# First version of a four-layer graph network kernel: dense masked attention in a runtime loop, a graph-attention layer and MLPs, with hand-written semaphores

A Trainium2 kernel in raw Bass, reviewed for correctness before it was run.

## The reference

~~~python
import numpy as np
import jax
import jax.numpy as jnp
def _softmax(x, axis=-1):
    return jax.nn.softmax(x, axis=axis)
def _gelu(x):
    return jax.nn.gelu(x, approximate=True)
def _silu(x):
    return jax.nn.silu(x)
def _sigmoid(x):
    return jax.nn.sigmoid(x)
def _layernorm(x, axis=-1, eps=1e-5):
    m = jnp.mean(x, axis=axis, keepdims=True)
    v = jnp.var(x, axis=axis, keepdims=True)
    return (x - m) / jnp.sqrt(v + eps)
def _scatter_add(tgt, idx, src, axis=0):
    return tgt.at[idx].add(src)
def _segment_sum(src, seg, n):
    return jax.ops.segment_sum(src, seg, n)
kernel_name = 'mk_adj_seq_d4_adj_256_c9ed00'
def setup_inputs(seed: int = 0):
    np.random.seed(seed)
    _w = jnp.asarray
    def _rec_inputs():
        import jax
        import jax.numpy as jnp
        _gk = jax.random.key(seed)
        x = -0.000929 + 1 * jax.random.normal(jax.random.fold_in(_gk, 1), (3327, 256), jnp.float32)
        _a = jax.random.bernoulli(jax.random.fold_in(_gk, 2), 0.00240457, (3327, 3327))
        _a = jnp.logical_or(_a, jnp.eye(3327, dtype=bool))
        adj = _a.astype(jnp.int32)
        return x, adj
    x, adj = _rec_inputs()
    def _L0_gnn_setup():
        import jax, jax.numpy as jnp
        import numpy as np
        DIM = 256
        HEADS = 8
        DIM_FF = 1024
        N = 4096
        HEAD_DIM = DIM // HEADS
        SCALE = HEAD_DIM ** (-0.5)
        def layer_norm(x, gamma, beta, eps=1e-05):
            mu = jnp.mean(x, axis=-1, keepdims=True)
            var = jnp.var(x, axis=-1, keepdims=True)
            return (x - mu) * jax.lax.rsqrt(var + eps) * gamma + beta
        key = jax.random.key(seed)
        ks = jax.random.split(key, 8)
        x = jax.random.normal(ks[0], (N, DIM), dtype=jnp.float32)
        adj = jax.random.randint(ks[1], (N, N), 0, 2, dtype=jnp.int32)
        adj = adj.at[jnp.arange(N), jnp.arange(N)].set(1)
        s = 1.0 / np.sqrt(DIM)
        w_qkv = jax.random.normal(ks[2], (DIM, 3 * DIM), dtype=jnp.float32) * s
        w_proj = jax.random.normal(ks[3], (DIM, DIM), dtype=jnp.float32) * s
        b_proj = jnp.zeros((DIM,), jnp.float32)
        w1 = jax.random.normal(ks[4], (DIM, DIM_FF), dtype=jnp.float32) * s
        b1 = jnp.zeros((DIM_FF,), jnp.float32)
        w2 = jax.random.normal(ks[5], (DIM_FF, DIM), dtype=jnp.float32) / np.sqrt(DIM_FF)
        b2 = jnp.zeros((DIM,), jnp.float32)
        g1 = jnp.ones((DIM,), jnp.float32)
        be1 = jnp.zeros((DIM,), jnp.float32)
        g2 = jnp.ones((DIM,), jnp.float32)
        be2 = jnp.zeros((DIM,), jnp.float32)
        return {'x': x, 'adj': adj, 'w_qkv': w_qkv, 'w_proj': w_proj, 'b_proj': b_proj, 'w1': w1, 'b1': b1, 'w2': w2, 'b2': b2, 'g1': g1, 'be1': be1, 'g2': g2, 'be2': be2}
    _L0_gnn_all = _L0_gnn_setup()
    _L0_gnn_in = {k: v for k, v in _L0_gnn_all.items() if k in ('w_qkv', 'w_proj', 'b_proj', 'w1', 'b1', 'w2', 'b2', 'g1', 'be1', 'g2', 'be2', )}
    del _L0_gnn_all
    def _L1_gnn_setup():
        import jax, jax.numpy as jnp
        import numpy as np
        N = 8192
        F = 256
        H = 64
        NEG = -9000000000000000.0
        EPS = 1e-05
        key = jax.random.key(seed)
        ks = jax.random.split(key, 6)
        x = jax.random.normal(ks[0], (N, F), jnp.float32)
        adj = jax.random.randint(ks[1], (N, N), 0, 2, jnp.int32)
        Wt = jax.random.normal(ks[2], (H, F), jnp.float32) * (1.0 / np.sqrt(F))
        bt = jnp.zeros((H,), jnp.float32)
        Wa = jax.random.normal(ks[3], (1, H), jnp.float32) * (1.0 / np.sqrt(H))
        ba = jnp.zeros((1,), jnp.float32)
        Wp = jax.random.normal(ks[4], (F, H), jnp.float32) * (1.0 / np.sqrt(H))
        bp = jnp.zeros((F,), jnp.float32)
        gamma = jnp.ones((F,), jnp.float32)
        beta = jnp.zeros((F,), jnp.float32)
        return dict(x=x, adj=adj, Wt=Wt, bt=bt, Wa=Wa, ba=ba, Wp=Wp, bp=bp, gamma=gamma, beta=beta)
    _L1_gnn_all = _L1_gnn_setup()
    _L1_gnn_in = {k: v for k, v in _L1_gnn_all.items() if k in ('Wt', 'bt', 'Wa', 'ba', 'Wp', 'bp', 'gamma', 'beta', )}
    del _L1_gnn_all
    def _L2_gnn_setup():
        import jax, jax.numpy as jnp
        import numpy as np
        DIM = 256
        HEADS = 8
        DIM_FF = 1024
        N = 4096
        HEAD_DIM = DIM // HEADS
        SCALE = HEAD_DIM ** (-0.5)
        def layer_norm(x, gamma, beta, eps=1e-05):
            mu = jnp.mean(x, axis=-1, keepdims=True)
            var = jnp.var(x, axis=-1, keepdims=True)
            return (x - mu) * jax.lax.rsqrt(var + eps) * gamma + beta
        key = jax.random.key(seed)
        ks = jax.random.split(key, 8)
        x = jax.random.normal(ks[0], (N, DIM), dtype=jnp.float32)
        adj = jax.random.randint(ks[1], (N, N), 0, 2, dtype=jnp.int32)
        adj = adj.at[jnp.arange(N), jnp.arange(N)].set(1)
        s = 1.0 / np.sqrt(DIM)
        w_qkv = jax.random.normal(ks[2], (DIM, 3 * DIM), dtype=jnp.float32) * s
        w_proj = jax.random.normal(ks[3], (DIM, DIM), dtype=jnp.float32) * s
        b_proj = jnp.zeros((DIM,), jnp.float32)
        w1 = jax.random.normal(ks[4], (DIM, DIM_FF), dtype=jnp.float32) * s
        b1 = jnp.zeros((DIM_FF,), jnp.float32)
        w2 = jax.random.normal(ks[5], (DIM_FF, DIM), dtype=jnp.float32) / np.sqrt(DIM_FF)
        b2 = jnp.zeros((DIM,), jnp.float32)
        g1 = jnp.ones((DIM,), jnp.float32)
        be1 = jnp.zeros((DIM,), jnp.float32)
        g2 = jnp.ones((DIM,), jnp.float32)
        be2 = jnp.zeros((DIM,), jnp.float32)
        return {'x': x, 'adj': adj, 'w_qkv': w_qkv, 'w_proj': w_proj, 'b_proj': b_proj, 'w1': w1, 'b1': b1, 'w2': w2, 'b2': b2, 'g1': g1, 'be1': be1, 'g2': g2, 'be2': be2}
    _L2_gnn_all = _L2_gnn_setup()
    _L2_gnn_in = {k: v for k, v in _L2_gnn_all.items() if k in ('w_qkv', 'w_proj', 'b_proj', 'w1', 'b1', 'w2', 'b2', 'g1', 'be1', 'g2', 'be2', )}
    del _L2_gnn_all
    def _L3_gnn_setup():
        import jax, jax.numpy as jnp
        import numpy as np
        DIM = 256
        HEADS = 8
        DIM_FF = 1024
        N = 4096
        HEAD_DIM = DIM // HEADS
        SCALE = HEAD_DIM ** (-0.5)
        def layer_norm(x, gamma, beta, eps=1e-05):
            mu = jnp.mean(x, axis=-1, keepdims=True)
            var = jnp.var(x, axis=-1, keepdims=True)
            return (x - mu) * jax.lax.rsqrt(var + eps) * gamma + beta
        key = jax.random.key(seed)
        ks = jax.random.split(key, 8)
        x = jax.random.normal(ks[0], (N, DIM), dtype=jnp.float32)
        adj = jax.random.randint(ks[1], (N, N), 0, 2, dtype=jnp.int32)
        adj = adj.at[jnp.arange(N), jnp.arange(N)].set(1)
        s = 1.0 / np.sqrt(DIM)
        w_qkv = jax.random.normal(ks[2], (DIM, 3 * DIM), dtype=jnp.float32) * s
        w_proj = jax.random.normal(ks[3], (DIM, DIM), dtype=jnp.float32) * s
        b_proj = jnp.zeros((DIM,), jnp.float32)
        w1 = jax.random.normal(ks[4], (DIM, DIM_FF), dtype=jnp.float32) * s
        b1 = jnp.zeros((DIM_FF,), jnp.float32)
        w2 = jax.random.normal(ks[5], (DIM_FF, DIM), dtype=jnp.float32) / np.sqrt(DIM_FF)
        b2 = jnp.zeros((DIM,), jnp.float32)
        g1 = jnp.ones((DIM,), jnp.float32)
        be1 = jnp.zeros((DIM,), jnp.float32)
        g2 = jnp.ones((DIM,), jnp.float32)
        be2 = jnp.zeros((DIM,), jnp.float32)
        return {'x': x, 'adj': adj, 'w_qkv': w_qkv, 'w_proj': w_proj, 'b_proj': b_proj, 'w1': w1, 'b1': b1, 'w2': w2, 'b2': b2, 'g1': g1, 'be1': be1, 'g2': g2, 'be2': be2}
    _L3_gnn_all = _L3_gnn_setup()
    _L3_gnn_in = {k: v for k, v in _L3_gnn_all.items() if k in ('w_qkv', 'w_proj', 'b_proj', 'w1', 'b1', 'w2', 'b2', 'g1', 'be1', 'g2', 'be2', )}
    del _L3_gnn_all
    return {
        "x": x,
        "adj": adj,
        "L0_gnn_w_qkv": _L0_gnn_in["w_qkv"],
        "L0_gnn_w_proj": _L0_gnn_in["w_proj"],
        "L0_gnn_b_proj": _L0_gnn_in["b_proj"],
        "L0_gnn_w1": _L0_gnn_in["w1"],
        "L0_gnn_b1": _L0_gnn_in["b1"],
        "L0_gnn_w2": _L0_gnn_in["w2"],
        "L0_gnn_b2": _L0_gnn_in["b2"],
        "L0_gnn_g1": _L0_gnn_in["g1"],
        "L0_gnn_be1": _L0_gnn_in["be1"],
        "L0_gnn_g2": _L0_gnn_in["g2"],
        "L0_gnn_be2": _L0_gnn_in["be2"],
        "L1_gnn_Wt": _L1_gnn_in["Wt"],
        "L1_gnn_bt": _L1_gnn_in["bt"],
        "L1_gnn_Wa": _L1_gnn_in["Wa"],
        "L1_gnn_ba": _L1_gnn_in["ba"],
        "L1_gnn_Wp": _L1_gnn_in["Wp"],
        "L1_gnn_bp": _L1_gnn_in["bp"],
        "L1_gnn_gamma": _L1_gnn_in["gamma"],
        "L1_gnn_beta": _L1_gnn_in["beta"],
        "L2_gnn_w_qkv": _L2_gnn_in["w_qkv"],
        "L2_gnn_w_proj": _L2_gnn_in["w_proj"],
        "L2_gnn_b_proj": _L2_gnn_in["b_proj"],
        "L2_gnn_w1": _L2_gnn_in["w1"],
        "L2_gnn_b1": _L2_gnn_in["b1"],
        "L2_gnn_w2": _L2_gnn_in["w2"],
        "L2_gnn_b2": _L2_gnn_in["b2"],
        "L2_gnn_g1": _L2_gnn_in["g1"],
        "L2_gnn_be1": _L2_gnn_in["be1"],
        "L2_gnn_g2": _L2_gnn_in["g2"],
        "L2_gnn_be2": _L2_gnn_in["be2"],
        "L3_gnn_w_qkv": _L3_gnn_in["w_qkv"],
        "L3_gnn_w_proj": _L3_gnn_in["w_proj"],
        "L3_gnn_b_proj": _L3_gnn_in["b_proj"],
        "L3_gnn_w1": _L3_gnn_in["w1"],
        "L3_gnn_b1": _L3_gnn_in["b1"],
        "L3_gnn_w2": _L3_gnn_in["w2"],
        "L3_gnn_b2": _L3_gnn_in["b2"],
        "L3_gnn_g1": _L3_gnn_in["g1"],
        "L3_gnn_be1": _L3_gnn_in["be1"],
        "L3_gnn_g2": _L3_gnn_in["g2"],
        "L3_gnn_be2": _L3_gnn_in["be2"],
    }
def reference(x, adj, L0_gnn_w_qkv, L0_gnn_w_proj, L0_gnn_b_proj, L0_gnn_w1, L0_gnn_b1, L0_gnn_w2, L0_gnn_b2, L0_gnn_g1, L0_gnn_be1, L0_gnn_g2, L0_gnn_be2, L1_gnn_Wt, L1_gnn_bt, L1_gnn_Wa, L1_gnn_ba, L1_gnn_Wp, L1_gnn_bp, L1_gnn_gamma, L1_gnn_beta, L2_gnn_w_qkv, L2_gnn_w_proj, L2_gnn_b_proj, L2_gnn_w1, L2_gnn_b1, L2_gnn_w2, L2_gnn_b2, L2_gnn_g1, L2_gnn_be1, L2_gnn_g2, L2_gnn_be2, L3_gnn_w_qkv, L3_gnn_w_proj, L3_gnn_b_proj, L3_gnn_w1, L3_gnn_b1, L3_gnn_w2, L3_gnn_b2, L3_gnn_g1, L3_gnn_be1, L3_gnn_g2, L3_gnn_be2):
    import jax
    import jax.numpy as jnp
    def _L0_gnn_ref(x, adj, w_qkv, w_proj, b_proj, w1, b1, w2, b2, g1, be1, g2, be2):
        import jax, jax.numpy as jnp
        import numpy as np
        DIM = 256
        HEADS = 8
        DIM_FF = 1024
        N = 4096
        HEAD_DIM = DIM // HEADS
        SCALE = HEAD_DIM ** (-0.5)
        def layer_norm(x, gamma, beta, eps=1e-05):
            mu = jnp.mean(x, axis=-1, keepdims=True)
            var = jnp.var(x, axis=-1, keepdims=True)
            return (x - mu) * jax.lax.rsqrt(var + eps) * gamma + beta
        n = x.shape[0]
        qkv = layer_norm(x, g1, be1) @ w_qkv
        qkv = qkv.reshape(n, 3, HEADS, HEAD_DIM)
        q, k, v = (qkv[:, 0], qkv[:, 1], qkv[:, 2])
        scores = jnp.einsum('nhd,mhd->hnm', q, k) * SCALE
        mask = (adj != 0)[None, :, :]
        scores = jnp.where(mask, scores, -jnp.inf)
        attn = jax.nn.softmax(scores, axis=-1)
        out = jnp.einsum('hnm,mhd->nhd', attn, v).reshape(n, DIM)
        x = x + out @ w_proj + b_proj
        h2 = layer_norm(x, g2, be2)
        ff = jax.nn.gelu(h2 @ w1 + b1) @ w2 + b2
        return x + ff
    def _L1_gnn_ref(x, adj, Wt, bt, Wa, ba, Wp, bp, gamma, beta):
        import jax, jax.numpy as jnp
        import numpy as np
        N = 8192
        F = 256
        H = 64
        NEG = -9000000000000000.0
        EPS = 1e-05
        h = x @ Wt.T + bt
        s = jax.nn.leaky_relu(h @ Wa.T + ba, negative_slope=0.2)
        scores = jnp.where(adj > 0, s, jnp.float32(NEG))
        w = jax.nn.softmax(scores, axis=1)
        neighbor = w @ h
        tf = neighbor @ Wp.T + bp
        y = x + tf
        mu = jnp.mean(y, axis=-1, keepdims=True)
        var = jnp.var(y, axis=-1, keepdims=True)
        return gamma * (y - mu) * jax.lax.rsqrt(var + EPS) + beta
    def _L2_gnn_ref(x, adj, w_qkv, w_proj, b_proj, w1, b1, w2, b2, g1, be1, g2, be2):
        import jax, jax.numpy as jnp
        import numpy as np
        DIM = 256
        HEADS = 8
        DIM_FF = 1024
        N = 4096
        HEAD_DIM = DIM // HEADS
        SCALE = HEAD_DIM ** (-0.5)
        def layer_norm(x, gamma, beta, eps=1e-05):
            mu = jnp.mean(x, axis=-1, keepdims=True)
            var = jnp.var(x, axis=-1, keepdims=True)
            return (x - mu) * jax.lax.rsqrt(var + eps) * gamma + beta
        n = x.shape[0]
        qkv = layer_norm(x, g1, be1) @ w_qkv
        qkv = qkv.reshape(n, 3, HEADS, HEAD_DIM)
        q, k, v = (qkv[:, 0], qkv[:, 1], qkv[:, 2])
        scores = jnp.einsum('nhd,mhd->hnm', q, k) * SCALE
        mask = (adj != 0)[None, :, :]
        scores = jnp.where(mask, scores, -jnp.inf)
        attn = jax.nn.softmax(scores, axis=-1)
        out = jnp.einsum('hnm,mhd->nhd', attn, v).reshape(n, DIM)
        x = x + out @ w_proj + b_proj
        h2 = layer_norm(x, g2, be2)
        ff = jax.nn.gelu(h2 @ w1 + b1) @ w2 + b2
        return x + ff
    def _L3_gnn_ref(x, adj, w_qkv, w_proj, b_proj, w1, b1, w2, b2, g1, be1, g2, be2):
        import jax, jax.numpy as jnp
        import numpy as np
        DIM = 256
        HEADS = 8
        DIM_FF = 1024
        N = 4096
        HEAD_DIM = DIM // HEADS
        SCALE = HEAD_DIM ** (-0.5)
        def layer_norm(x, gamma, beta, eps=1e-05):
            mu = jnp.mean(x, axis=-1, keepdims=True)
            var = jnp.var(x, axis=-1, keepdims=True)
            return (x - mu) * jax.lax.rsqrt(var + eps) * gamma + beta
        n = x.shape[0]
        qkv = layer_norm(x, g1, be1) @ w_qkv
        qkv = qkv.reshape(n, 3, HEADS, HEAD_DIM)
        q, k, v = (qkv[:, 0], qkv[:, 1], qkv[:, 2])
        scores = jnp.einsum('nhd,mhd->hnm', q, k) * SCALE
        mask = (adj != 0)[None, :, :]
        scores = jnp.where(mask, scores, -jnp.inf)
        attn = jax.nn.softmax(scores, axis=-1)
        out = jnp.einsum('hnm,mhd->nhd', attn, v).reshape(n, DIM)
        x = x + out @ w_proj + b_proj
        h2 = layer_norm(x, g2, be2)
        ff = jax.nn.gelu(h2 @ w1 + b1) @ w2 + b2
        return x + ff
    x = _L0_gnn_ref(x, adj, L0_gnn_w_qkv, L0_gnn_w_proj, L0_gnn_b_proj, L0_gnn_w1, L0_gnn_b1, L0_gnn_w2, L0_gnn_b2, L0_gnn_g1, L0_gnn_be1, L0_gnn_g2, L0_gnn_be2)
    x = _L1_gnn_ref(x, adj, L1_gnn_Wt, L1_gnn_bt, L1_gnn_Wa, L1_gnn_ba, L1_gnn_Wp, L1_gnn_bp, L1_gnn_gamma, L1_gnn_beta)
    x = _L2_gnn_ref(x, adj, L2_gnn_w_qkv, L2_gnn_w_proj, L2_gnn_b_proj, L2_gnn_w1, L2_gnn_b1, L2_gnn_w2, L2_gnn_b2, L2_gnn_g1, L2_gnn_be1, L2_gnn_g2, L2_gnn_be2)
    x = _L3_gnn_ref(x, adj, L3_gnn_w_qkv, L3_gnn_w_proj, L3_gnn_b_proj, L3_gnn_w1, L3_gnn_b1, L3_gnn_w2, L3_gnn_b2, L3_gnn_g1, L3_gnn_be1, L3_gnn_g2, L3_gnn_be2)
    return x
_drawn_inputs = setup_inputs
def setup_inputs(seed=0):
    import zlib
    import numpy as np
    out = dict(_drawn_inputs(seed))
    spreads = {'L0_gnn_b_proj': (0.0, 0.1),
     'L0_gnn_b1': (0.0, 0.1),
     'L0_gnn_b2': (0.0, 0.1),
     'L0_gnn_g1': (1.0, 0.2),
     'L0_gnn_be1': (0.0, 0.1),
     'L0_gnn_g2': (1.0, 0.2),
     'L0_gnn_be2': (0.0, 0.1),
     'L1_gnn_bt': (0.0, 0.1),
     'L1_gnn_bp': (0.0, 0.1),
     'L1_gnn_gamma': (1.0, 0.2),
     'L1_gnn_beta': (0.0, 0.1),
     'L2_gnn_b_proj': (0.0, 0.1),
     'L2_gnn_b1': (0.0, 0.1),
     'L2_gnn_b2': (0.0, 0.1),
     'L2_gnn_g1': (1.0, 0.2),
     'L2_gnn_be1': (0.0, 0.1),
     'L2_gnn_g2': (1.0, 0.2),
     'L2_gnn_be2': (0.0, 0.1),
     'L3_gnn_b_proj': (0.0, 0.1),
     'L3_gnn_b1': (0.0, 0.1),
     'L3_gnn_b2': (0.0, 0.1),
     'L3_gnn_g1': (1.0, 0.2),
     'L3_gnn_be1': (0.0, 0.1),
     'L3_gnn_g2': (1.0, 0.2),
     'L3_gnn_be2': (0.0, 0.27)}
    factors = {}
    for name, (base, spread) in spreads.items():
        noise = np.random.default_rng([zlib.crc32(name.encode()), seed]).standard_normal(out[name].shape)
        drawn = base * np.exp(spread * noise) if base else spread * noise
        out[name] = jnp.asarray(drawn.astype(out[name].dtype))
    for name, factor in factors.items():
        out[name] = (out[name] * factor).astype(out[name].dtype)
    return out
~~~

## The kernel

A first version; none has passed the check yet.

The kernel runs three transformer layers and one graph-attention layer over 3327 nodes, padded to 26 tiles of 128. Node features stay in SBUF, q is kept as three bf16 parts, and k and v go through DRAM. Attention is dense: for each group of four heads a runtime loop over query tiles forms all 3328 scores, adds the adjacency mask, takes the softmax and multiplies by v. The graph-attention layer sums neighbours by matmul with an fp8 transposed adjacency, and a small queue class emits each wait and increment.

~~~python
from contextlib import ExitStack
import numpy as np
import concourse.bass as bass
from concourse import mybir
ALU = mybir.AluOpType
ACT = mybir.ActivationFunctionType
F32 = mybir.dt.float32
BF16 = mybir.dt.bfloat16
F8 = mybir.dt.float8e4
I32 = mybir.dt.int32
U32 = mybir.dt.uint32
AX_X = mybir.AxisListType.X
RMAX = bass.bass_isa.ReduceOp.max
P = 128
HEADS = 8
GROUP = 4
EPS = 1e-5
NEG = -9e15
MASKED = -1e30
RSQRT_MAGIC = float(0x5F3759DF)
GELU_CUBE = 0.044715
GELU_SCALE = 0.7978845608028654
class Counter:
    def __init__(self, sem):
        self.sem, self.value = sem, 0
    def up(self, by):
        self.value += by
        return (self, self.value)
class Queues:
    def __init__(self, ends):
        self.ends = ends
        self.steps = {k: [] for k in ("sync", "pe", "dve", "act", "pool")}
    def put(self, engine, waits, make, counter=None, by=1):
        mark = counter.up(by) if counter is not None else None
        self.steps[engine].append(([w for w in waits if w is not None], make, counter, by))
        return mark
    def pe(self, make, *waits, end=True):
        return self.put("pe", waits, make, self.ends["pe"] if end else None)
    def dve(self, make, *waits):
        return self.put("dve", waits, make, self.ends["dve"])
    def act(self, make, *waits):
        return self.put("act", waits, make, self.ends["act"])
    def pool(self, make, *waits):
        return self.put("pool", waits, make, self.ends["pool"])
    def load(self, out, in_, landed, *waits, engine="sync"):
        return self.put(engine, waits, lambda e: e.dma_start(out, in_), landed, 16)
    def emit(self, block):
        for name, on in (("sync", block.sync), ("pe", block.tensor), ("dve", block.vector),
                         ("act", block.scalar), ("pool", block.gpsimd)):
            def program(e, steps=self.steps[name]):
                passed = {}
                for waits, make, counter, by in steps:
                    for c, value in waits:
                        if passed.get(id(c), 0) < value:
                            e.wait_ge(c.sem, value)
                            passed[id(c)] = value
                    ins = make(e)
                    if counter is not None:
                        ins.then_inc(counter.sem, by)
            on(program)
            self.steps[name] = []
def graph_layers(nc, x_d, adj_d, layers_d, gat_d, out_d, n_real):
    NP, D = x_d.shape
    T = NP // P
    PAIRS = T // 2
    HD = D // HEADS
    KD = D // P
    FF = layers_d[0]["w1"].shape[1]
    KF = FF // P
    GH = gat_d["wt"].shape[1]
    SCALE = float(HD) ** -0.5
    GW = 3 * GH + 1
    kv_d = [nc.dram_tensor(f"kv_rows_{i}", [NP, 2 * D], F32).ap() for i in range(2)]
    adjT_d = nc.dram_tensor("adj_transposed", [T, P, NP], F8).ap()
    att_d = nc.dram_tensor("dense_attention_out", [NP, D], F32).ap()
    with ExitStack() as top:
        def sem(n):
            return top.enter_context(nc.semaphore(n))
        times = {}
        def sbuf(n, shape, dt=F32, where=top):
            times[n] = times.get(n, 0) + 1
            n += f"_{times[n]}" if times[n] > 1 else ""
            return where.enter_context(nc.sbuf_tensor(n, shape, dt))
        x = sbuf("x_nodes", [P, T, D])
        q_parts = sbuf("q_parts", [P, T, 3, D], BF16)
        identf = sbuf("identity_f32", [P, P])
        identb = sbuf("identity_bf16", [P, P], BF16)
        w_qkv = sbuf("w_qkv", [P, KD, 3 * D])
        w_proj = sbuf("w_proj", [P, KD, D])
        w_1 = sbuf("w_1", [P, KD, FF])
        w_2 = sbuf("w_2", [P, KF, D])
        cols = sbuf("bias_and_norm_columns", [P, KF + 4 * KD])
        rows = sbuf("bias_rows", [P, 2, D])
        att = sbuf("attention_pair", [P, 2, 2, D])
        attT = sbuf("attention_transposed", [P, KD, 2 * P])
        xn = sbuf("normalised", [P, 2, D])
        h2T = sbuf("ff_input_transposed", [P, KD, 2 * P])
        h1T = sbuf("qkv_input_transposed", [P, KD, 2 * P])
        ffh = sbuf("ff_hidden", [P, KF, 2 * P])
        ffu = sbuf("ff_gelu_argument", [P, KF, 2 * P])
        xb1 = sbuf("x_plus_b_proj", [P, 2, D])
        xb2 = sbuf("x_plus_b2", [P, 2, D])
        kv_st = sbuf("kv_to_store", [P, 2, 2 * D])
        q_rest = sbuf("q_rest", [P, 2, D])
        stat = sbuf("norm_statistics", [P, 2, 6])
        mv = sbuf("mean_and_variance", [P, 2, 2])
        nw = sbuf("rsqrt_work", [P, 6, 2])
        gh = sbuf("h_parts_and_one", [P, T, GW], BF16)
        gs = sbuf("gat_row_scores", [P, T])
        psum = lambda n, shape: top.enter_context(nc.psum_tensor(n, shape, F32))
        ps_q = psum("ps_q", [P, 2, 512])
        ps_a = psum("ps_a", [P, 512])
        ps_t = psum("ps_t", [P, 512])
        ps_w = psum("ps_w", [P, 2, 512])
        ps_o = psum("ps_o", [P, 2, 512])
        ends = {k: Counter(sem("steps_done_" + k)) for k in ("pe", "dve", "act", "pool")}
        loop_ends = {k: sem("dense_steps_done_" + k) for k in ("pe", "dve", "act", "pool")}
        loop_dma = [sem(f"dense_loaded_{i}") for i in range(3)]
        loop_sems = range(loop_ends["pe"].num, loop_dma[-1].num + 1)
        s_w = Counter(sem("weights_landed"))
        s_w2 = Counter(sem("qkv_weights_landed"))
        s_x = Counter(sem("x_landed"))
        s_adj = [Counter(sem(f"adj_landed_{i}")) for i in range(2)]
        s_at = [Counter(sem(f"adj_transposed_moved_{i}")) for i in range(3)]
        s_kv = [Counter(sem(f"kv_stored_{i}")) for i in range(2)]
        s_ad = [Counter(sem(f"dense_attention_landed_{i}")) for i in range(2)]
        s_out = Counter(sem("out_stored"))
        Q = Queues(ends)
        last = {}
        cb1, cg2, cbe2, cg1, cbe1 = 0, KF, KF + KD, KF + 2 * KD, KF + 3 * KD
        def load_main_weights(L):
            d = layers_d[L]
            Q.load(w_proj[:], d["w_proj"].rearrange("(k p) n -> p k n", p=P), s_w)
            Q.load(cols[:, 0:cg1], d["cols"][:, 0:cg1], s_w)
            Q.load(rows[:], d["rows"], s_w)
            Q.load(w_1[:], d["w1"].rearrange("(k p) n -> p k n", p=P), s_w)
            return Q.load(w_2[:], d["w2"].rearrange("(k p) n -> p k n", p=P), s_w)
        def load_qkv_weights(L):
            d = layers_d[L]
            Q.load(cols[:, cg1:], d["cols"][:, cg1:], s_w2)
            return Q.load(w_qkv[:], d["w_qkv"].rearrange("(k p) n -> p k n", p=P), s_w2)
        def normalise(src, ready):
            m = ready
            for i in range(2):
                m = Q.dve(lambda e, i=i: e.bn_stats(stat[:, i, :], src[:, i, :]), ready)
            for i in range(2):
                m = Q.dve(lambda e, i=i: e.bn_aggr(mv[:, i, :], stat[:, i, :]), m)
            var = mv[:, :, 1]
            v, hv, y, a, sh = (nw[:, j, :] for j in range(5))
            Q.dve(lambda e: e.tensor_scalar(v, var, EPS, None, ALU.add), m)
            m = Q.dve(lambda e: e.tensor_scalar(hv, var, EPS, -0.5, ALU.add, ALU.mult), m)
            m = Q.dve(lambda e: e.tensor_scalar(sh.bitcast(I32), v.bitcast(I32), 1, None, ALU.logical_shift_right), m)
            m = Q.dve(lambda e: e.tensor_scalar(y.bitcast(I32), sh.bitcast(I32), -1.0, RSQRT_MAGIC, ALU.mult, ALU.add), m)
            for _ in range(3):
                m = Q.dve(lambda e: e.tensor_tensor(a, y, y, ALU.mult), m)
                m = Q.dve(lambda e: e.tensor_tensor(a, a, hv, ALU.mult), m)
                m = Q.dve(lambda e: e.scalar_tensor_tensor(out=y, in0=a, scalar=1.5, in1=y, op0=ALU.add, op1=ALU.mult), m)
            for i in range(2):
                w = Q.dve(lambda e, i=i: e.tensor_scalar(xn[:, i, :], src[:, i, :], mv[:, i, 0:1], y[:, i:i + 1],
                                                         ALU.subtract, ALU.mult), m, last.get("xn"))
            return w
        def transpose_pair(src, ready, width=D):
            for k in range(KD):
                for i in range(2):
                    o = (2 * k + i) * P
                    m = Q.pe(lambda e, k=k, i=i, o=o: e.transpose(ps_t[:, o:o + P], src[:, i, k * P:(k + 1) * P], identf[:]),
                             ready, last.get("ps_t"), end=(k, i) == (KD - 1, 1))
            return m
        def scaled_out(dst, name, g_col, b_col, turned, ready):
            for k in range(KD):
                m = Q.act(lambda e, k=k: e.activation(dst[:, k, :], ps_t[:, k * 2 * P:(k + 1) * 2 * P], ACT.Identity,
                                                      bias=cols[:, b_col + k:b_col + k + 1],
                                                      scale=cols[:, g_col + k:g_col + k + 1]),
                          turned, last.get(name), ready)
            last["ps_t"] = m
            return m
        def qkv_stages(g, table, after, qkv_w):
            s = {}
            def norm():
                s["n"] = normalise(x[:, 2 * g:2 * g + 2, :], after())
            def turn():
                t = transpose_pair(xn, s["n"])
                last["xn"] = t
                s["h"] = scaled_out(h1T, "h1T", cg1, cbe1, t, qkv_w)
            def tile(i):
                t = 2 * g + i
                for c0, c1 in ((0, 512), (512, 768)):
                    for k in range(KD):
                        m = Q.pe(lambda e, i=i, k=k, c0=c0, c1=c1: e.matmul(
                            ps_o[:, c0 // 512, 0:c1 - c0], h1T[:, k, i * P:(i + 1) * P], w_qkv[:, k, c0:c1],
                            start=(k == 0), stop=(k == KD - 1)), s["h"], qkv_w, last.get("ps_o0"), last.get("ps_o1"),
                            end=(c0 and k == KD - 1))
                last["h1T"] = m
                qh, qm, ql = (q_parts[:, t, j, :] for j in range(3))
                a1 = Q.act(lambda e: e.activation(qh, ps_o[:, 0, 0:D], ACT.Copy), m, last.get(("q", t)))
                a2 = Q.act(lambda e: e.activation(kv_st[:, i, 0:D], ps_o[:, 0, D:2 * D], ACT.Copy), m, last.get(("kv_st", i)))
                a3 = Q.act(lambda e: e.activation(kv_st[:, i, D:2 * D], ps_o[:, 1, 0:D], ACT.Copy), m)
                d1 = Q.dve(lambda e: e.tensor_tensor(q_rest[:, i, :], ps_o[:, 0, 0:D], qh, ALU.subtract), a2, m,
                           last.get(("q_rest", i)))
                p1 = Q.pool(lambda e: e.tensor_copy(qm, q_rest[:, i, :]), d1)
                p2 = Q.pool(lambda e: e.tensor_tensor(ql, q_rest[:, i, :], qm, ALU.subtract), p1)
                last[("q_rest", i)] = p2
                last["ps_o0"], last["ps_o1"] = d1, a3
                last[("kv_st", i)] = Q.load(kv_d[table][t * P:(t + 1) * P, :], kv_st[:, i, :], s_kv[i], a2, a3)
            return [norm, turn, lambda: tile(0), lambda: tile(1)]
        def gat_input_stages(g, after, gw):
            s = {}
            def turn():
                t = transpose_pair(x[:, 2 * g:2 * g + 2, :], after())
                s["h"] = Q.act(lambda e: e.activation(h1T[:].rearrange("p k n -> p (k n)"), ps_t[:], ACT.Copy), t, last.get("h1T"))
                last["ps_t"] = s["h"]
            def tile(i):
                t = 2 * g + i
                for k in range(KD):
                    m = Q.pe(lambda e, k=k: e.matmul(ps_o[:, 0, 0:GH], h1T[:, k, i * P:(i + 1) * P], g_wt[:, k, :],
                                                     start=(k == 0), stop=(k == KD - 1)), s["h"], gw, last.get("ps_o0"),
                             end=k == KD - 1)
                last["h1T"] = m
                hf = g_work[:, i, 0:GH]
                hr = g_work[:, i, GH:2 * GH]
                hw = g_work[:, i, 2 * GH:3 * GH]
                d = Q.dve(lambda e: e.tensor_tensor(hf, ps_o[:, 0, 0:GH], g_rows[:, 0:GH], ALU.add), m, gw, last.get(("gw", i)))
                last["ps_o0"] = d
                a = Q.dve(lambda e: e.tensor_tensor_reduce(hw, hf, g_rows[:, GH:2 * GH], 1.0, 0.0, ALU.mult, ALU.add,
                                                           gs[:, t:t + 1]), d)
                p = Q.pool(lambda e: e.tensor_copy(gh[:, t, 0:GH], hf), d)
                p = Q.pool(lambda e: e.tensor_tensor(hr, hf, gh[:, t, 0:GH], ALU.subtract), p, d)
                p = Q.pool(lambda e: e.tensor_copy(gh[:, t, GH:2 * GH], hr), p)
                p = Q.pool(lambda e: e.tensor_tensor(gh[:, t, 2 * GH:3 * GH], hr, gh[:, t, GH:2 * GH], ALU.subtract), p)
                last[("gw", i)] = p
                last["gs"] = a
                last["gh"] = p
            return [turn, lambda: tile(0), lambda: tile(1)]
        def mlp_stages(g, att_ready, wts, then):
            s = {}
            b = g % 2
            xp = x[:, 2 * g:2 * g + 2, :]
            row = lambda j: rows[:, j, :].unsqueeze(1).to_broadcast([P, 2, D])
            def project():
                t = transpose_pair(att[:, b], att_ready())
                last[("att", b)] = t
                a = Q.act(lambda e: e.activation(attT[:].rearrange("p k n -> p (k n)"), ps_t[:], ACT.Copy), t, last.get("attT"))
                last["ps_t"] = a
                p = Q.pool(lambda e: e.tensor_tensor(xb1[:], xp, row(0), ALU.add), wts, last.get("xb1"), last.get("x"))
                for i in range(2):
                    for k in range(KD):
                        m = Q.pe(lambda e, i=i, k=k: e.matmul(ps_o[:, 0, i * D:(i + 1) * D], attT[:, k, i * P:(i + 1) * P],
                                                              w_proj[:, k, :], start=(k == 0), stop=(k == KD - 1)),
                                 a, wts, last.get("ps_o0"), end=(i == 1 and k == KD - 1))
                last["attT"] = m
                d = Q.dve(lambda e: e.tensor_tensor(xp, ps_o[:, 0, :].rearrange("p (i n) -> p i n", i=2), xb1[:], ALU.add), m, p)
                last["ps_o0"] = last["xb1"] = d
                s["x1"] = d
                s["xb2"] = Q.pool(lambda e: e.tensor_tensor(xb2[:], xp, row(1), ALU.add), d, last.get("xb2"))
            def norm():
                s["n"] = normalise(xp, s["x1"])
            def turn():
                t = transpose_pair(xn, s["n"])
                last["xn"] = t
                s["h"] = scaled_out(h2T, "h2T", cg2, cbe2, t, wts)
            def up(c):
                bank = c % 2
                for j in range(2):
                    f = 2 * c + j
                    for k in range(KD):
                        m = Q.pe(lambda e, j=j, f=f, k=k: e.matmul(ps_w[:, bank, j * 2 * P:(j + 1) * 2 * P],
                                                                   w_1[:, k, f * P:(f + 1) * P], h2T[:, k, :],
                                                                   start=(k == 0), stop=(k == KD - 1)),
                                 s["h"], wts, last.get(("ps_w", bank)), end=(j == 1 and k == KD - 1))
                last["h2T"] = m
                for j in range(2):
                    f = 2 * c + j
                    src = ps_w[:, bank, j * 2 * P:(j + 1) * 2 * P]
                    Q.act(lambda e, f=f, src=src: e.activation(ffh[:, f, :], src, ACT.Identity, bias=cols[:, cb1 + f:cb1 + f + 1]),
                          m, last.get(("ffh", f // 4)))
                    a = Q.act(lambda e, f=f, src=src: e.activation(ffu[:, f, :], src, ACT.Square, bias=cols[:, cb1 + f:cb1 + f + 1]),
                              m, last.get(("ffu", f // 4)))
                last[("ps_w", bank)] = a
                if c % 2:
                    half = c // 2
                    hh, uu = ffh[:, 4 * half:4 * half + 4, :], ffu[:, 4 * half:4 * half + 4, :]
                    p = Q.dve(lambda e: e.scalar_tensor_tensor(out=uu, in0=uu, scalar=1.0 / GELU_CUBE, in1=hh, op0=ALU.add,
                                                                op1=ALU.mult), a)
                    a = Q.act(lambda e: e.activation(uu, uu, ACT.Tanh, scale=GELU_SCALE * GELU_CUBE), p)
                    s[("g", half)] = Q.dve(lambda e: e.scalar_tensor_tensor(out=hh, in0=uu, scalar=1.0, in1=hh, op0=ALU.add,
                                                                            op1=ALU.mult), a)
                    last[("ffu", half)] = s[("g", half)]
            def down():
                for i in range(2):
                    for f in range(KF):
                        m = Q.pe(lambda e, i=i, f=f: e.matmul(ps_o[:, 1, i * D:(i + 1) * D], ffh[:, f, i * P:(i + 1) * P],
                                                              w_2[:, f, :], start=(f == 0), stop=(f == KF - 1)),
                                 s[("g", f // 4)], wts, last.get("ps_o1"), end=(i == 1 and f == KF - 1))
                last[("ffh", 0)] = last[("ffh", 1)] = m
                d = Q.dve(lambda e: e.scalar_tensor_tensor(out=xp, in0=ps_o[:, 1, :].rearrange("p (i n) -> p i n", i=2),
                                                           scalar=0.5, in1=xb2[:], op0=ALU.mult, op1=ALU.add), m, s["xb2"])
                last["ps_o1"] = last["xb2"] = d
                s["x2"] = d
            return [project, norm, turn, lambda: up(0), lambda: up(1), lambda: up(2), lambda: up(3), down] + then(lambda: s["x2"])
        def store_stage(g, after):
            def store():
                for i in range(2):
                    t = 2 * g + i
                    n = min(P, n_real - t * P)
                    last["out"] = Q.load(out_d[t * P:t * P + n, :], x[0:n, t, :], s_out, after())
            return [store]
        with ExitStack() as ph:
            adj_i = sbuf("adj_rows", [P, 2, NP], I32, ph)
            adj_b = sbuf("adj_rows_bf16", [P, 2, NP], BF16, ph)
            at_st = sbuf("adj_transposed_tile", [P, 2, NP], F8, ph)
            p1 = Q.pool(lambda e: e.memset(identf[:], 0.0))
            p1 = Q.pool(lambda e: e.affine_select(out=identf[:], in_=identf[:], compare_op=ALU.not_equal, fill=1.0, base=0,
                                                  pattern=[[-1, P]], channel_multiplier=1), p1)
            ident_ready = Q.pool(lambda e: e.tensor_copy(identb[:], identf[:]), p1)
            Q.pool(lambda e: e.memset(gh[:], 1.0))
            for g in range(PAIRS):
                xl = Q.load(x[:, 2 * g:2 * g + 2, :], x_d[2 * g * P:(2 * g + 2) * P, :].rearrange("(i p) d -> p i d", p=P), s_x)
                if g == 0:
                    qw = load_qkv_weights(0)
                elif g == 1:
                    load_main_weights(0)
            xl_all = xl
            def transpose_adj(t):
                b = t % 2
                landed = Q.load(adj_i[:, b, :], adj_d[t * P:(t + 1) * P, :], s_adj[b], last.get(("adj_i", b)))
                a = Q.act(lambda e: e.activation(adj_b[:, b, :], adj_i[:, b, :], ACT.Sign), landed, last.get(("adj_b", b)))
                last[("adj_i", b)] = a
                for n, m0 in enumerate(range(0, T, 8)):
                    bank = n % 2
                    view = ps_w[:, bank, :].bitcast(BF16)
                    cnt = min(8, T - m0)
                    for m in range(cnt):
                        tr = Q.pe(lambda e, m=m, m0=m0, view=view: e.transpose(
                            view[:, m * P:(m + 1) * P], adj_b[:, b, (m0 + m) * P:(m0 + m + 1) * P], identb[:]),
                            a, ident_ready, last.get(("ps_w", bank)), end=m == cnt - 1)
                    dst = at_st[:, b, m0 * P:(m0 + cnt) * P]
                    if n % 2:
                        c = Q.act(lambda e, dst=dst, view=view, cnt=cnt: e.activation(dst, view[:, 0:cnt * P], ACT.Copy, saturate=False),
                                  tr, last.get(("at_st", b)))
                    else:
                        c = Q.dve(lambda e, dst=dst, view=view, cnt=cnt: e.tensor_copy(dst, view[:, 0:cnt * P], saturate=False),
                                  tr, last.get(("at_st", b)))
                    last[("ps_w", bank)] = c
                last[("adj_b", b)] = tr
                last[("at_st", b)] = Q.load(adjT_d[t], at_st[:, b, :], s_at[b], last[("ps_w", 0)], last[("ps_w", 1)])
            for g in range(PAIRS):
                st = qkv_stages(g, 0, lambda: xl_all, qw)
                transpose_adj(2 * g)
                st[0](); st[1]()
                transpose_adj(2 * g + 1)
                st[2](); st[3]()
            finish(Q, nc, [s_x, s_w, s_w2] + s_adj + s_at + s_kv)
        last.clear()
        def dense_attention(table):
            S0, S1, S2 = (lambda: Counter(loop_dma[0])), (lambda: Counter(loop_dma[1])), (lambda: Counter(loop_dma[2]))
            with ExitStack() as ph:
                mask = sbuf("dense_mask", [P, NP], I32, ph)
                sc = sbuf("dense_scores", [P, NP], F32, ph)
                kT = sbuf("dense_keys_transposed", [P, NP], F32, ph)
                vg = sbuf("dense_values", [P, T, P], F32, ph)
                pT = sbuf("dense_weights_transposed", [P, 2, 512], F32, ph)
                qp = sbuf("dense_q_parts", [P, 3, P], BF16, ph)
                qT = sbuf("dense_q_transposed", [P, P], F32, ph)
                og = sbuf("dense_out_tile", [P, P], F32, ph)
                st = sbuf("dense_row_statistics", [P, 4], F32, ph)
                banks = [ps_q[:, 0, :], ps_q[:, 1, :], ps_a[:], ps_t[:], ps_w[:, 0, :], ps_w[:, 1, :], ps_o[:, 0, :]]
                maskf = mask[:].bitcast(F32)
                for grp in range(HEADS // GROUP):
                    c0 = grp * P
                    q = Queues({k: Counter(s) for k, s in loop_ends.items()})
                    s0, s1, s2 = S0(), S1(), S2()
                    kl = q.load(sc[:].rearrange("p (t c) -> p t c", c=P),
                                kv_d[table][:, c0:c0 + P].rearrange("(t p) c -> p t c", p=P), s0)
                    vl = q.load(vg[:], kv_d[table][:, D + c0:D + c0 + P].rearrange("(t p) c -> p t c", p=P), s1)
                    evac = None
                    for m0 in range(0, T, 4):
                        cnt = min(4, T - m0)
                        for m in range(cnt):
                            tr = q.pe(lambda e, m=m, m0=m0: e.transpose(ps_t[:, m * P:(m + 1) * P], sc[:, (m0 + m) * P:(m0 + m + 1) * P],
                                                                        identf[:]), kl, evac, end=m == cnt - 1)
                        evac = q.dve(lambda e, m0=m0, cnt=cnt: e.tensor_copy(kT[:, m0 * P:(m0 + cnt) * P], ps_t[:, 0:cnt * P]), tr)
                    with nc.Block() as block:
                        q.put("sync", [vl, evac], lambda e: e.nop())
                        q.emit(block)
                    nc.all_engine_barrier(sems_to_clear=loop_sems)
                    with nc.Fori(0, T) as it:
                        q = Queues({k: Counter(s) for k, s in loop_ends.items()})
                        s0, s1, s2 = S0(), S1(), S2()
                        ml = q.load(mask[:], adj_d[bass.ds(it * P, P), :], s0)
                        ql = q.load(qp[:], q_parts[:, bass.ds(it, 1), :, c0:c0 + P], s1)
                        mk = q.dve(lambda e: e.tensor_scalar(maskf, mask[:], 0, MASKED, ALU.is_equal, ALU.mult), ml)
                        for j in range(3):
                            m = q.pe(lambda e, j=j: e.matmul(ps_o[:, 1, 0:P], qp[:, j, :], identb[:], start=(j == 0), stop=(j == 2)),
                                     ql, end=j == 2)
                        qt = q.dve(lambda e: e.tensor_copy(qT[:], ps_o[:, 1, 0:P]), m)
                        freed = ov = None
                        for h in range(GROUP):
                            r0 = h * HD
                            for c in range(0, NP, 512):
                                w = min(512, NP - c)
                                m = q.pe(lambda e, c=c, w=w, r0=r0: e.matmul(banks[c // 512][:, 0:w], qT[r0:r0 + HD, :], kT[r0:r0 + HD, c:c + w],
                                                                             start=True, stop=True), qt, freed, end=c + w == NP)
                            d = None
                            for c in range(0, NP, 512):
                                w = min(512, NP - c)
                                d = q.dve(lambda e, c=c, w=w: e.tensor_tensor_reduce(
                                    sc[:, c:c + w], banks[c // 512][:, 0:w], maskf[:, c:c + w], 1.0,
                                    -3e38 if c == 0 else st[:, 0:1], ALU.add, ALU.max, st[:, 0:1]), m, mk, d, freed)
                            d = q.dve(lambda e: e.tensor_scalar(st[:, 1:2], st[:, 0:1], -SCALE, None, ALU.mult), d, freed)
                            a = q.act(lambda e: e.activation(sc[:], sc[:], ACT.Exp, bias=st[:, 1:2], scale=SCALE, accum_out=st[:, 2:3]), d)
                            rd = q.dve(lambda e: e.reciprocal(st[:, 3:4], st[:, 2:3]), a)
                            pv = [None, None]
                            for n, m0 in enumerate(range(0, T, 4)):
                                cnt = min(4, T - m0)
                                for m in range(cnt):
                                    tr = q.pe(lambda e, m=m, m0=m0, n=n: e.transpose(banks[n][:, m * P:(m + 1) * P],
                                                                                    sc[:, (m0 + m) * P:(m0 + m + 1) * P], identf[:]),
                                              a, d, end=m == cnt - 1)
                                ev = q.act(lambda e, n=n, cnt=cnt: e.activation(pT[:, n % 2, 0:cnt * P], banks[n][:, 0:cnt * P], ACT.Copy),
                                           tr, pv[n % 2])
                                for m in range(cnt):
                                    mm = q.pe(lambda e, m=m, m0=m0, n=n, r0=r0: e.matmul(
                                        ps_o[:, 1, 0:HD], pT[:, n % 2, m * P:(m + 1) * P], vg[:, m0 + m, r0:r0 + HD],
                                        start=(m0 + m == 0), stop=(m0 + m == T - 1)), ev, ov, qt, end=m == cnt - 1)
                                pv[n % 2] = mm
                            freed = ov = q.dve(lambda e, r0=r0: e.tensor_scalar(og[:, r0:r0 + HD], ps_o[:, 1, 0:HD], st[:, 3:4], None, ALU.mult),
                                               mm, rd)
                        done = q.load(att_d[bass.ds(it * P, P), c0:c0 + P], og[:], s2, ov)
                        q.put("sync", [done], lambda e: e.nop())
                        with nc.Block() as block:
                            q.emit(block)
                        nc.all_engine_barrier(sems_to_clear=loop_sems)
        def transformer_layer(L, table, next_table):
            dense_attention(table)
            if L > 0:
                wm = load_main_weights(L)
            else:
                wm = (s_w, s_w.value)
            qw = None
            if L == 1:
                qw = load_qkv_weights(2)
            if L == 0:
                gw = load_gat()
            for g in range(PAIRS):
                b = g % 2
                al = Q.load(att[:, b], att_d[2 * g * P:(2 * g + 2) * P, :].rearrange("(i p) d -> p i d", p=P), s_ad[b], last.get(("att", b)))
                if L == 0:
                    then = lambda x2, g=g: gat_input_stages(g, x2, gw)
                elif L == 1:
                    then = lambda x2, g=g: qkv_stages(g, next_table, x2, qw)
                else:
                    then = lambda x2, g=g: store_stage(g, x2)
                for f in mlp_stages(g, lambda al=al: al, wm, then):
                    f()
            finish(Q, nc, [s_w, s_w2, s_out] + s_kv + s_ad)
            last.clear()
        g_wt = sbuf("gat_wt", [P, KD, GH])
        g_wp = sbuf("gat_wp", [GH, D])
        g_rows = sbuf("gat_rows", [P, 2 * GH + 1 + 3 * D])
        g_work = sbuf("gat_work", [P, 2, 3 * GH])
        o_bp = 2 * GH + 1
        def load_gat():
            Q.load(g_wt[:], gat_d["wt"].rearrange("(k p) n -> p k n", p=P), s_w)
            Q.load(g_wp[:], gat_d["wp"], s_w)
            return Q.load(g_rows[:], gat_d["rows"], s_w)
        def gat_layer(next_table):
            qw = load_qkv_weights(1)
            with ExitStack() as ph:
                atb = sbuf("adj_transposed_in", [P, 3, NP], F8, ph)
                ga = sbuf("gat_sums", [P, 2, GW], F32, ph)
                ones = sbuf("ones", [P, P], BF16, ph)
                ef = sbuf("gat_row_weights", [P, 6, T], F32, ph)
                htot = sbuf("h_total", [P, 3 * GH], F32, ph)
                hsum = sbuf("h_total_sum", [P, GH], F32, ph)
                nb = sbuf("neighbour_mean", [P, 2, GH], F32, ph)
                dn = sbuf("gat_denominator", [P, 2, 2], F32, ph)
                nbT = sbuf("neighbour_transposed", [GH, 2 * P], F32, ph)
                xbp = sbuf("x_plus_bp", [P, 2, D], F32, ph)
                on = Q.pool(lambda e: e.memset(ones[:], 1.0))
                for t in range(T):
                    n = min(P, n_real - t * P)
                    m = Q.pe(lambda e, t=t, n=n: e.matmul(ps_a[:, 0:3 * GH], ones[0:n, :], gh[0:n, t, 0:3 * GH],
                                                          start=(t == 0), stop=(t == T - 1)), on, end=t == T - 1)
                a = Q.act(lambda e: e.activation(htot[:], ps_a[:, 0:3 * GH], ACT.Copy), m)
                d = Q.dve(lambda e: e.tensor_tensor(hsum[:], htot[:, 0:GH], htot[:, GH:2 * GH], ALU.add), a)
                hs = Q.dve(lambda e: e.tensor_tensor(hsum[:], hsum[:], htot[:, 2 * GH:3 * GH], ALU.add), d)
                s_, mx, ee, ff, dif, fn = (ef[:, j, :] for j in range(6))
                d = Q.dve(lambda e: e.tensor_scalar(mx, gs[:], g_rows[:, 2 * GH:2 * GH + 1], None, ALU.add))
                d = Q.dve(lambda e: e.scalar_tensor_tensor(out=s_, in0=mx, scalar=0.2, in1=mx, op0=ALU.mult, op1=ALU.max), d)
                d = Q.dve(lambda e: e.tensor_scalar(mx, s_, NEG, None, ALU.max), d)
                d1 = Q.dve(lambda e: e.tensor_tensor(ee, s_, mx, ALU.subtract), d)
                d2 = Q.dve(lambda e: e.tensor_scalar(ff, mx, -1.0, NEG, ALU.mult, ALU.add), d)
                a1 = Q.act(lambda e: e.activation(ef[:, 2:4, :], ef[:, 2:4, :], ACT.Exp), d2)
                d = Q.dve(lambda e: e.tensor_tensor(dif, ee, ff, ALU.subtract), a1)
                rw = Q.dve(lambda e: e.tensor_scalar(fn, ff, float(n_real), None, ALU.mult), d)
                def aggregate(t):
                    b = t % 3
                    al = Q.load(atb[:, b, :], adjT_d[t], s_at[b], last.get(("atb", b)))
                    for m0 in range(T):
                        m = Q.pe(lambda e, m0=m0: e.matmul(ps_q[:, t % 2, 0:GW], atb[:, b, m0 * P:(m0 + 1) * P], gh[:, m0, :],
                                                           start=(m0 == 0), stop=(m0 == T - 1)), al, last.get(("ps_q", t % 2)),
                                 end=m0 == T - 1)
                    last[("atb", b)] = m
                    return m
                def rest(g, sums):
                    xp = x[:, 2 * g:2 * g + 2, :]
                    row = lambda j: g_rows[:, o_bp + j * D:o_bp + (j + 1) * D].unsqueeze(1).to_broadcast([P, 2, D])
                    s = {}
                    def mean_of(i):
                        t = 2 * g + i
                        G = lambda j: ga[:, i, j * GH:(j + 1) * GH]
                        a = Q.act(lambda e: e.activation(ga[:, i, :], ps_q[:, i, 0:GW], ACT.Copy), sums[i], last.get(("ga", i)))
                        last[("ps_q", i)] = a
                        d = Q.dve(lambda e: e.tensor_tensor(G(0), G(0), G(1), ALU.add), a)
                        d = Q.dve(lambda e: e.tensor_tensor(G(0), G(0), G(2), ALU.add), d)
                        d = Q.dve(lambda e: e.tensor_scalar(G(0), G(0), dif[:, t:t + 1], None, ALU.mult), d, rw)
                        d = Q.dve(lambda e: e.scalar_tensor_tensor(out=G(1), in0=hsum[:], scalar=ff[:, t:t + 1], in1=G(0),
                                                                   op0=ALU.mult, op1=ALU.add), d, hs)
                        c = Q.dve(lambda e: e.tensor_scalar(dn[:, i, 0:1], ga[:, i, 3 * GH:GW], dif[:, t:t + 1], fn[:, t:t + 1],
                                                            ALU.mult, ALU.add), a, rw)
                        c = Q.dve(lambda e: e.reciprocal(dn[:, i, 1:2], dn[:, i, 0:1]), c)
                        d = Q.dve(lambda e: e.tensor_scalar(nb[:, i, :], G(1), dn[:, i, 1:2], None, ALU.mult), c, d, last.get(("nb", i)))
                        last[("ga", i)] = d
                        s["nb"] = d
                    def mean():
                        for i in range(2):
                            mean_of(i)
                    def project():
                        for i in range(2):
                            m = Q.pe(lambda e, i=i: e.transpose(ps_t[0:GH, i * P:(i + 1) * P], nb[:, i, :], identf[:]), s["nb"],
                                     last.get("ps_t"), end=i == 1)
                        last[("nb", 0)] = last[("nb", 1)] = m
                        a = Q.act(lambda e: e.activation(nbT[:], ps_t[0:GH, 0:2 * P], ACT.Copy), m, last.get("nbT"))
                        last["ps_t"] = a
                        p = Q.pool(lambda e: e.tensor_tensor(xbp[:], xp, row(0), ALU.add), last.get("xbp"))
                        for i in range(2):
                            m = Q.pe(lambda e, i=i: e.matmul(ps_o[:, 0, i * D:(i + 1) * D], nbT[:, i * P:(i + 1) * P], g_wp[:],
                                                             start=True, stop=True), a, last.get("ps_o0"), end=i == 1)
                        last["nbT"] = m
                        d = Q.dve(lambda e: e.tensor_tensor(xp, ps_o[:, 0, :].rearrange("p (i n) -> p i n", i=2), xbp[:], ALU.add), m, p)
                        last["ps_o0"] = last["xbp"] = d
                        n = normalise(xp, d)
                        p = Q.pool(lambda e: e.tensor_tensor(xp, xn[:], row(1), ALU.mult), n)
                        last["xn"] = p
                        s["y"] = Q.pool(lambda e: e.tensor_tensor(xp, xp, row(2), ALU.add), p)
                    return [mean, project] + qkv_stages(g, next_table, lambda: s["y"], qw)
                for g in range(PAIRS):
                    sums = [aggregate(2 * g), aggregate(2 * g + 1)]
                    for f in rest(g, sums):
                        f()
                finish(Q, nc, [s_w2] + s_at + s_kv)
            last.clear()
        transformer_layer(0, 0, None)
        gat_layer(1)
        transformer_layer(1, 1, 0)
        transformer_layer(2, 0, None)
def finish(Q, nc, dma_counters):
    for c in dma_counters:
        if c.value:
            Q.put("sync", [(c, c.value)], lambda e: e.nop())
    with nc.Block() as block:
        Q.emit(block)
def kernel(**inputs):
    import concourse.bacc as bacc
    from concourse.bass_utils import run_bass_kernel_spmd as run
    nc = bacc.Bacc("TRN2", target_bir_lowering=False, num_devices=1)
    arrays = {}
    def put(name, a):
        a = np.ascontiguousarray(a)
        arrays[name] = a
        return nc.dram_tensor(name, a.shape, mybir.dt.from_np(a.dtype), kind="ExternalInput").ap()
    x, adj = np.asarray(inputs["x"]), np.asarray(inputs["adj"])
    n, d = x.shape
    padded = -(-n // P) * P
    xp = np.zeros((padded, d), x.dtype)
    xp[:n] = x
    ap = np.eye(padded, dtype=adj.dtype)
    ap[:n, :n] = adj
    x_d, adj_d = put("x_in", xp), put("adj_in", ap)
    def columns(v):
        return np.asarray(v).reshape(-1, P).T
    def rows(v):
        return np.broadcast_to(np.asarray(v).reshape(1, -1), (P, np.asarray(v).size))
    layers = []
    for L in ("L0", "L2", "L3"):
        a = {k: np.asarray(inputs[f"{L}_gnn_{k}"]) for k in
             ("w_qkv", "w_proj", "b_proj", "w1", "b1", "w2", "b2", "g1", "be1", "g2", "be2")}
        cols = np.concatenate([columns(a[k]) for k in ("b1", "g2", "be2", "g1", "be1")], axis=1)
        rws = np.stack([rows(a["b_proj"]), rows(a["b2"])], axis=1)
        layers.append({**{k: put(f"{L}_{k}", a[k]) for k in ("w_qkv", "w_proj", "w1", "w2")},
                       "cols": put(f"{L}_cols", cols), "rows": put(f"{L}_rows", rws)})
    g = {k: np.asarray(inputs[f"L1_gnn_{k}"]) for k in ("Wt", "bt", "Wa", "ba", "Wp", "bp", "gamma", "beta")}
    gat = {"wt": put("L1_wt", g["Wt"].T), "wp": put("L1_wp", g["Wp"].T),
           "rows": put("L1_rows", np.concatenate([rows(g[k]) for k in ("bt", "Wa", "ba", "bp", "gamma", "beta")], axis=1))}
    out_d = nc.dram_tensor("out", (n, d), F32, kind="ExternalOutput").ap()
    graph_layers(nc, x_d, adj_d, layers, gat, out_d, n)
    return run(nc, [arrays], core_ids=[0]).results[0]["out"]
~~~

## The check

The check is the build for the chip, then a run in the instruction-level simulator with its race detector on. The run must end, and the outputs must be finite and agree with the reference within bounds. The ways it can end:

A. it passes
B. a data race: two accesses to the same memory (SBUF, PSUM or DRAM) that nothing orders, a PSUM bank conflict among them
C. a semaphore race: a wait that different increments can meet, or an increment or clear that is not ordered with a wait and can change what the wait sees
D. deadlock or hang: instructions wait on each other for ever, whether the build finds the cycle, the simulator stops, or the run times out
E. NaN or inf turns up in an output or on the way
F. wrong values: finite, but they differ from the reference by more than the check allows
G. a read of memory that was never written or still holds another tile's data, or an access out of bounds
H. the build refuses the kernel: no space, an operand or instruction that the hardware rules do not allow, or a check of the builder such as low-precision accumulation
I. the chip stops the program with an error

## The review, before the run

Sizes: NP=3328, T=26, PAIRS=13, KD=2, KF=8, GH=64, GW=193.

**Space.** Long-lived SBUF tensors take about 149.8 KB per partition, with `g_wt`, `g_wp`, `g_rows` and `g_work` included. The dense phase adds four 13,312-byte tensors, `pT` (4,096) and about 1.8 KB. That makes about 209.0 KB against roughly 213.0 KB usable (Trainium skill, SBUF page), so it fits by about 4 KB. The first phase peaks near 190 KB. PSUM is exactly eight banks.

**Queues.** Every wait names a mark returned by an earlier `put`, so in-order engines cannot form a cycle. Engine counters have one incrementer each. Shared DMA counters are waited at the total reached by the loads they count: `xl_all` is 13·16=208, `s_w` is 80 and then 128 after `load_gat` (208 and 288 in the later layers), and `s_w2` is 32, 64, 96. `s_adj`, `s_at`, `s_kv` and `s_ad` have one transfer in flight per semaphore, because the next waits for the consumer of the last.

**Dense loop semaphores.** Counters restart at zero each trip. `done` follows `ov`, which transitively follows all PE, ACT and DVE work of the trip. `all_engine_barrier(sems_to_clear=loop_sems)` then clears seven semaphores, assumed to be numbered consecutively. The preload waits `vl` and `evac` and clears before the first trip.

**Dense loop buffers.** Seven score chunks (the last 256 wide) use `banks[0..6]`; bank 1 of `ps_o` is kept for q and PV. The next head's scores wait `freed`, which follows the last PV matmul and therefore every evacuation. `pT` halves are guarded by `pv[n % 2]`, and across heads by `tr`. `sc` is rewritten only after `freed`. The chunk maxima chain through `st[:, 0:1]`, each waiting on `d`.

**Pair stages.**
- `ps_t`, `ps_w`, `ps_o0` and `ps_o1` each carry the last reader.
- In `tile`, DVE's `d1` waits `a2`, so ACT and DVE do not read bank 0 together; `a3` reads bank 1.
- In the graph-attention layer `xn` is written by DVE, read by Pool, written again by DVE and read by PE; each write waits for the last reader through `last["xn"]`.
- `xp` is overwritten in `down` only after `s["xb2"]`.
- `mv`, `stat` and `nw` are reused only after DVE has waited past their readers.
- `transpose_pair` names no identity mark, but PE has already waited `ident_ready` in `transpose_adj`.
- `finish` waits only on DMA; the last Pool write of `q_parts` relies on the drain and barrier at the end of `Block`.

**PSUM groups.** Two groups sharing a bank run one after the other. A later `start` clears bits and not data (Trainium skill, PSUM page), so the finished half survives.

**Values.**
- Padding gives node 3327 only itself; real rows have zero in column 3327.
- Scores plus −1e30 exponentiate to 0, and each row has its diagonal, so the maximum is finite.
- The inverse square root rounds its seed in fp32, then takes three Newton steps.
- GELU is built from u² and tanh, with the half applied in `down`.
- Graph-attention weights are uniform over neighbours, since the score depends only on the row; `ff` becomes 0.
- `hsum` uses 127 rows of the last tile.
- Weight and `cols` loads match the layer index, and the `kv_d` tables alternate 0, 1, 0.

**Uninitialised reads.** `x`, `kT`, `at_st`, `gh` (memset to one), `att_d` and `kv_d` are all fully written before use.

**Least trust.** The loop body and the aggregation use forms where the builder has the last word:
- `q_parts[:, bass.ds(it, 1), :, c0:c0 + P]` is [128,1,3,128] against `qp[:]` of [128,3,128].
- For the fourth head, `qT[r0:r0 + HD, :]` starts at partition 96. The Trainium skill's TensorE page allows 0/32/64/96, but the builder may be stricter.
- `tensor_tensor_reduce` takes a tensor as its initial value.
- The aggregation mixes fp8 and bf16 operands.

No ordering or arithmetic fault was found.

Chances: A 0.51, B 0.08, C 0.03, D 0.07, E 0.03, F 0.07, G 0.02, H 0.18, I 0.01.
Forecast: A

## The result

The version passed the check.

## Why

The pass says that the build accepted the kernel, that the race detector stayed silent and that the values agreed. The explanations below come from reading. No variant was run, so every named slip is marked "not run".

**Deadlock.** `put` returns a mark only for a step already in the list, and every wait uses such a mark or, in `finish` and in `wm`, the value a counter has already reached in the list. The order of the `put` calls is therefore one order in which all queues can advance. A PE step with `end=False` returns `None`, which `put` filters out.

**The dense loop's semaphores.** One trip raises PE by 1 + 4·(1+7+7) = 61, DVE by 2 + 4·(7+3) = 42, ACT by 4·8 = 32, and each of the three DMA semaphores by 16. The counters start from zero again on every trip. `q.put("sync", [done], lambda e: e.nop())` holds the sync queue until the store of `og` has landed, and only then does `all_engine_barrier(sems_to_clear=loop_sems)` clear. Without that step, increments could arrive after the clear, and the next trip could overwrite `og` while it was being read (not run).

**Inside a head.** PE order does much of the work. The transposes wait for `a`, the exponential, which itself waits for the DVE reductions. That makes `sc` final and frees the seven banks. PV matmuls wait for `ev`. A transpose group comes after the PV matmuls of earlier groups on PE, so `tr` already frees the `pT` half. `pv[n % 2]` and `freed` repeat much of this order. Taking `a` and `d` out of the transposes' waits would let PE read `sc` and overwrite score banks still in use (not run).

**Shared DMA counters.** `wm = (s_w, s_w.value)` is 80 for the first layer, and `load_gat` adds 48 to the same semaphore. This is safe because `finish(Q, nc, [s_x, s_w, s_w2] + s_adj + s_at + s_kv)` has already waited for 80. If nothing had shown the old loads landed before the new ones were issued, the new loads could help meet a wait meant for the old ones (not run).

**PSUM in `tile`.** `d1` waits for `a2` and not only for `a1`. With `a1` alone, DVE could read bank 0 while ACT still read its key columns (not run).

**Deferred code.** The lambdas run later, in `emit`. Varying loop values are bound as defaults, as in `lambda e, m=m, m0=m0, n=n, r0=r0`; the rest belong to one function call. An unbound `m0` would make every deferred step use its last value (not run). The name `m` is also used for both a mark and an index, but each head assigns a mark before it waits on `m`.

**Numbers.** `MASKED` is finite, so the `is_equal` and `mult` pair gives 0 for a kept entry. With minus infinity it would form 0 times infinity (not run). In the graph-attention layer `ee` becomes 1 and `ff` becomes 0, so the result is the plain neighbour mean. The GELU's missing half returns as `scalar=0.5` in `down`.

**Not settled.** The pass does not show the error margin, nor which of the repeated waits are needed. The seven semaphores' numbers and the way `Block` orders its end against the next phase are not printed. The pass is only consistent with both.

## On a chip

No chip run is shown. From the code, accuracy stays open: `Exp` and `Tanh` come from ScalarE, and the inverse square root starts from an fp32-rounded integer seed that is written back as int32. Timing is also open, and nothing shown measures it.

## The review in hindsight

The forecast was right. Two checks decided it: that every wait names a mark from an earlier `put`, and that the dense loop clears its semaphores only after `done`, which follows all the trip's work. The SBUF sum of about 209.0 KB against 213.0 KB also removed a likely build refusal by arithmetic.

There are gaps. The review never checked variable capture, although every queued step is built by a lambda that runs later in `emit`. Unbound loop values there could have given wrong addresses (not run), and reading the default arguments and the names left free would have closed the point.

It left consecutive semaphore numbers as "assumed". It also left four operand forms to the builder, which explains the 0.18 on H; the build took all four.

It credited `freed` and `pv[n % 2]` with guarding the banks and `pT`. That is true, but PE order together with `ev` and `tr` already gives most of that order. The 127-row detail for `hsum` is correct but carries no weight, since `hsum` is multiplied by `ff`, which is 0.

On `s_w` it listed 80 and then 128 without saying why 80 cannot be met by the later loads. The reason is the first phase's `finish`.

## What to carry to other kernels

In a kernel with hand-written semaphores that resets them on each loop trip, count the increments of one trip and check that every DMA and every engine step of the trip has finished before the clear. Where several loads share a semaphore, a wait below the final total needs either that the loads it counts were already waited for, or that no later load is issued until that wait has been met; find the line that does it. Where instructions are built by deferred functions, check which loop values each one captures. Work out tight SBUF budgets in bytes against the usable size.
